# A change to a kernel

A Trainium2 kernel in raw Bass. Each change is traced through the code before it is run; then its result is given, and at the end why.

## The inputs

From the reference program:

~~~python
kernel_name = 'mk_seq_preln_d1_jaxref_r4_06a885'
_drawn_inputs = setup_inputs
def setup_inputs(seed: int=0):
    np.random.seed(seed)
    _w = jnp.asarray
    def _L0_attn_setup():
        import jax, jax.numpy as jnp
        import numpy as np
        D_MODEL = 256
        H = 4
        DK = 128
        DV = 64
        EPS = 1e-05
        SCALE = DK ** (-0.5)
        def _delta_rule(q, k, v, beta):
            b = q.shape[0]
            qt = jnp.moveaxis(q, 1, 0)
            kt = jnp.moveaxis(k, 1, 0)
            vt = jnp.moveaxis(v, 1, 0)
            bt = jnp.moveaxis(beta, 1, 0)
            S0 = jnp.zeros((b, H, DK, DV), q.dtype)
            def step(S, inp):
                q_t, k_t, v_t, b_t = inp
                pred = jnp.einsum('bhk,bhkv->bhv', k_t, S)
                delta = (v_t - pred) * b_t[..., None]
                S = S + k_t[..., :, None] * delta[..., None, :]
                o_t = jnp.einsum('bhk,bhkv->bhv', q_t, S)
                return (S, o_t)
            _, o = jax.lax.scan(step, S0, (qt, kt, vt, bt))
            return jnp.moveaxis(o, 0, 1)
        key = jax.random.key(seed)
        ks = jax.random.split(key, 8)
        w = lambda k, i, o: jax.random.normal(k, (i, o), jnp.float32) * 2.0 ** (-2.5) * (6.0 / (i + o)) ** 0.5 * 2
        return {'x': jax.random.normal(ks[0], (2, 1024, D_MODEL), jnp.float32), 'Wq': w(ks[1], D_MODEL, H * DK), 'Wk': w(ks[2], D_MODEL, H * DK), 'Wv': w(ks[3], D_MODEL, H * DV), 'Wb': w(ks[4], D_MODEL, H), 'Wg': w(ks[5], D_MODEL, H * DV), 'Wo': w(ks[6], H * DV, D_MODEL), 'norm_w': jnp.ones((DV,), jnp.float32)}
    _L0_attn_in = _L0_attn_setup()
    def _L0_ffn_setup():
        import jax, jax.numpy as jnp
        import numpy as np
        B, S, D, E, K = (4, 512, 256, 8, 2)
        H = 4 * D
        key = jax.random.key(seed)
        k0, k1, k2, k3 = jax.random.split(key, 4)
        x = jax.random.normal(k0, (B, S, D), dtype=jnp.float32)
        router_w = jax.random.normal(k1, (E, D), dtype=jnp.float32) * 0.02
        w1 = jax.random.normal(k2, (E, H, D), dtype=jnp.float32) * 0.02
        w2 = jax.random.normal(k3, (E, D, H), dtype=jnp.float32) * 0.02
        return {'x': x, 'router_w': router_w, 'w1': w1, 'w2': w2}
    _L0_ffn_in = _L0_ffn_setup()
    _d = {'L0_attn_x': _L0_attn_in['x'], 'L0_attn_Wq': _L0_attn_in['Wq'], 'L0_attn_Wk': _L0_attn_in['Wk'], 'L0_attn_Wv': _L0_attn_in['Wv'], 'L0_attn_Wb': _L0_attn_in['Wb'], 'L0_attn_Wg': _L0_attn_in['Wg'], 'L0_attn_Wo': _L0_attn_in['Wo'], 'L0_attn_norm_w': _L0_attn_in['norm_w'], 'L0_ffn_router_w': _L0_ffn_in['router_w'], 'L0_ffn_w1': _L0_ffn_in['w1'], 'L0_ffn_w2': _L0_ffn_in['w2']}
    _x0 = _d['L0_attn_x']
    _d['L0_attn_x'] = jax.random.normal(jax.random.fold_in(jax.random.key(seed), 1), (8, 512, 256), dtype=_x0.dtype)
    del _x0
    return _d
def setup_inputs(seed=0):
    import zlib
    import numpy as np
    out = dict(_drawn_inputs(seed))
    spreads = {'L0_attn_norm_w': (1.0, 0.2)}
    factors = {}
    for name, (base, spread) in spreads.items():
        noise = np.random.default_rng([zlib.crc32(name.encode()), seed]).standard_normal(out[name].shape)
        drawn = base * np.exp(spread * noise) if base else spread * noise
        out[name] = jnp.asarray(drawn.astype(out[name].dtype))
    for name, factor in factors.items():
        out[name] = (out[name] * factor).astype(out[name].dtype)
    return out
~~~

## The kernel

This version passes the check below. Parts that the changes do not touch are left out, as marked.

~~~python
import concourse.bass as bass
from concourse import mybir
from contextlib import ExitStack
P = 128
B, N, D = 8, 512, 256
H, DK, DV = 4, 128, 64
E, HID = 8, 1024
T = B * N // P
C = N // P
KC = D // P
KH = HID // P
EPS = 1e-5
PE_TOK = 2 * P
REGION = B * N + PE_TOK
SPARE = E * REGION
ROWS = SPARE + PE_TOK
RW = D + 4
# ... lines 18 to 26 left out
W_SCALE = 256.0
H_SCALE = 64.0
PIECE = 2 * E * HID // T
def build(nc, x, wq, wk, wvg, wb, wo, norm_w, router, w1, w2, fconst, iconst, out):
# ... lines 31 to 33 left out
    with ctx:
        def sb(name, shape, dt=fp32):
            return ctx.enter_context(nc.sbuf_tensor(name, shape, dt))
        def sem(name):
            return ctx.enter_context(nc.semaphore(name))
        routed = nc.dram_tensor("routed_rows", [ROWS, RW], fp32, kind="Internal").ap()
# ... lines 40 to 62 left out
        ident = fc[:, 0:128]
# ... lines 64 to 72 left out
        x_s = sb("x_s", [P, C, D])
# ... lines 74 to 89 left out
        X = sb("X", [P, 2, H, P], fp16)
        XT = sb("XT", [P, 2, H, P], fp16)
# ... lines 92 to 95 left out
        S = sb("S", [P, H, DV])
# ... lines 97 to 100 left out
        rowA = sb("rowA", [P, 2 * C, RW])
        xn2T = sb("xn2T", [P, KC, P])
        wst = sb("wst", [P, PIECE])
# ... lines 104 to 119 left out
        first = sb("first", [P, C, E])
# ... lines 121 to 123 left out
        rbase = sb("rbase", [P, C, E])
        pos = sb("pos", [P, C, E])
        slot = sb("slot", [P, 2, C], i32)
# ... lines 127 to 172 left out
        s_wsh = sem("attention_weight_hi")
        s_wsl = sem("attention_weight_lo")
        s_x = [sem(f"x_loaded{c}") for c in range(C)]
# ... lines 176 to 182 stand in the diff
        pool_engine = nc.gpsimd
        s_xn = sem("xn_ready")
        s_xnTp = sem("xnT_in_psum")
# ... lines 186 to 212 left out
        s_Xi = sem("inverse_initialised")
# ... lines 214 to 246 left out
        s_xn2 = sem("xn2_ready")
# ... lines 248 to 258 left out
        s_scat = [sem(f"rows_scattered{c}") for c in range(C)]
# ... lines 260 to 263 left out
        s_dve = sem("dve_step")
# ... lines 265 to 276 left out
        def up_to(eng, s, per, t, k):
            b, c = t
            value = b * (per * C) + (per * c + k)
            if not (isinstance(value, int) and value <= 0):
                eng.wait_ge(s, value)
        def hold(eng):
            eng.sem_inc(s_held[eng is pool_engine])
        def before_(t, n):
            return (t[0], t[1] - n)
        def after_(t, n=1):
            return (t[0], t[1] + n)
# ... lines 288 to 301 left out
        def level_mask(lev, transposed, heads):
            m = mask_s[:, 2 * lev + transposed, :].rearrange("p (n s) -> p n s", s=1 << lev).unsqueeze(1)
            return m.broadcast_to([P, heads, 64 >> lev, 1 << lev])
        def col(ap, n):
            return ap.unsqueeze(2).broadcast_to([P, ap.shape[1], n])
        @block.sync
        def _(sp):
# ... lines 309 to 313 left out
            sp.dma_start(x_s[:, 0, :], x[0, :, :]).then_inc(s_x[0], 16)
            for dst, src in early + late:
                sp.dma_start(dst, src).then_inc(s_const, 16)
# ... lines 317 to 341 stand in the diff
            sp.dma_start(table_f_dram, tab_f[:, 0:1]).then_inc(s_tabd, 16)
            sp.wait_ge(s_tabd, 32)
            up_to(sp, s_ops, 1, (B - 1, C - 1), 1)
            sp.dma_start(tab[0:1, :], table_dram.rearrange("p n -> (p n)").unsqueeze(0)).then_inc(s_tab, 16)
            sp.dma_start(experts_b[:, 0:P], table_f_dram.rearrange("p n -> (p n)").partition_broadcast(P)).then_inc(s_tab, 16)
            sp.wait_ge(s_tab, 32)
            sp.wait_ge(s_pads, 16 * PADS)
            for c in range(C):
                sp.wait_ge(s_scat[c], 32 * B + 16)
            def load_rows(i, q):
                row = sp.value_load(tab[0:1, bass.ds(i * 8 + (2 * q + 1), 1)], min_val=0, max_val=SPARE)
                sp.dma_start(xg[:, q % 4, :, :], routed[bass.ds(row, PE_TOK), :].rearrange("(a p) n -> p a n", p=P))\
# ... lines 354 to 356 left out
            def expert_body(i, last):
                for q in range(4):
# ... lines 359 to 361 left out
                    if not (isinstance(value, int) and value <= 0):
                        sp.wait_ge(s_yrow, value)
                    load_rows(i, q + 3)
            expert_body(0, False)
            with sp.Fori(1, MAXT // 4 - 1) as i:
# ... lines 367 to 369 left out
        def _(pool):
# ... lines 371 to 374 left out
            def rsqrt(dst, src, n):
                return pool.tensor_tensor(dst, src, half_neg[:, 0:n], ALU.pow)
            def ln1(t):
                up_to(pool, s_mv, 1, t, 1)
                rsqrt(rstd[:, :], mv[:, 1:2], 1).then_inc(s_rstd, 1)
            def kscale_(t):
                up_to(pool, s_karg, 1, t, 1)
# ... lines 382 to 390 stand in the diff
                else:
                    n = PIECE // D
                    at = bass.ds(b * (C * n) + c * n, n)
                    lo, hi, src = w2_s[:, at, 1, :], w2_s[:, at, 0, :], wst[:, :].rearrange("p (m n) -> p m n", n=D)
                pool.tensor_tensor(lo, src, hi, ALU.subtract).then_inc(s_wlo, 1)
            def low_parts(t):
# ... lines 397 to 402 left out
            def l_low(t):
                up_to(pool, s_rps, 1, before_(t, 1), 1)
                up_to(pool, s_Lh, 1, t, 1)
                pool.tensor_tensor(Ll[:, :, :], nL, Lh[:, t[1] % 2, :, :], ALU.subtract).then_inc(s_Ll, 1)
            def epilogue(t):
                up_to(pool, s_oarg, 1, t, 1)
                rsqrt(ors[:, :], oarg[:, :], H).then_inc(s_ors, 1)
# ... lines 410 to 423 stand in the diff
            pool.memset(rowA[:, C:2 * C, :], 0.0).then_inc(s_spare, 1)
            pool.wait_ge(s_spare, 1)
            pool.tensor_scalar(rowA[:, C:2 * C, D + 3], rowA[:, C:2 * C, D + 3], lane, float(B * N), ALU.add, ALU.add).then_inc(s_spare, 1)
            pool.wait_ge(s_spare, 2)
            for c in range(C):
                part = c % 2 * 64
                pool.dma_start(routed[SPARE + 64 * c:SPARE + 64 * (c + 1), :], rowA[part:part + 64, C + c, :]).then_inc(s_scat[c], 16)
            def body(b, par, first, last):
# ... lines 432 to 458 stand in the diff
                    pool.indirect_dma_start(
                        out=routed, out_offset=bass.IndirectOffsetOnAxis(ap=pad_idx[:, a, e:e + 1], axis=0),
                        in_=zrow[:, :], in_offset=None).then_inc(s_pads, 16)
            pool.dma_start(out[B * N:B * N + P, :], zrow[:, 0:D]).then_inc(s_pads, 16)
            pool.wait_ge(s_pads, 16 * PADS)
            for c in range(C):
                pool.wait_ge(s_x1out[c], 16 * B)
            def accumulate(i, q):
                pool.wait_ge(s_yrow, i * 4 + (q + 1))
                for a in range(2):
# ... lines 469 to 471 left out
                    hold(pool)
                    pool.indirect_dma_start(
                        out=out, out_offset=bass.IndirectOffsetOnAxis(ap=yidx[:, q, a:a + 1], axis=0),
                        in_=yrow[:, q % 2, a, :], in_offset=None, compute_op=ALU.add).then_inc(s_acc, 16)
# ... lines 476 to 482 left out
        def _(act):
            def evac(dst, src, scale=1.0):
                return act.activation(dst, src, ACT.Copy, scale=scale)
            def xnT_evac(t):
# ... lines 487 to 489 left out
                evac(xnT[:, 0, :, :].rearrange("p k n -> p (k n)"), p_xnT).then_inc(s_xnTs, 1)
            def k_square(t):
                up_to(act, s_karg, 1, before_(t, 1), 1)
                up_to(act, s_Ll, 1, before_(t, 1), 1)
                up_to(act, s_kps, 1, t, 1)
                for h in range(H):
                    act.activation(sq[:, h, :], p_kv[:, h * DK:(h + 1) * DK], ACT.Square, accum_out=ks[:, h:h + 1]).then_inc(s_ksq, 1)
            def beta_exp(t):
                up_to(act, s_karg, 1, before_(t, 1), 1)
                up_to(act, s_bps, 1, t, 1)
                act.activation(eb[:, :], p_beta, ACT.Exp, scale=-1.0 / A_SCALE).then_inc(s_eb, 1)
            def q_evac(t):
                up_to(act, s_ops, 1, before_(t, 2), 1)
                up_to(act, s_qps, 1, t, 1)
                act.activation(KQ[:, t[1] % 2, 0, :, 1, :], p_q, ACT.Copy, scale=Q_SCALE).then_inc(s_qs, 1)
            def kT_evac(t):
                up_to(act, s_kTp, 1, t, 1)
                evac(KQ[:, t[1] % 2, 0, :, 0, :], p_kT).then_inc(s_kTs, 1)
            def kprime_hi(t):
                up_to(act, s_ops, 1, before_(t, 1), 1)
                up_to(act, s_kp, 1, t, 1)
                evac(Kp_s[:, 0, :, :], Kp[:, t[1] % 2, :, :]).then_inc(s_kh, 1)
            def scores_hi(t):
                up_to(act, s_ops, 1, before_(t, 1), 1)
                up_to(act, s_AT, 2, t, 2)
                evac(AT_s[:, 0, :, :], AT[:, t[1] % 2, :, :]).then_inc(s_ATh, 1)
            def r_hi(t):
                up_to(act, s_wps, 1, before_(t, 1), 1)
                up_to(act, s_r, 1, t, 1)
                evac(R_s[:, 0, :, :], Vp[:, t[1] % 2, :, :], R_SCALE).then_inc(s_rh, 1)
            def state_hi(t):
                up_to(act, s_s, 1, t, 1)
                evac(S_s[:, 0, :, :], S[:, :, :], S_SCALE).then_inc(s_sh, 1)
# ... lines 523 to 527 left out
            def l_high(t):
# ... lines 529 to 531 left out
                evac(Lh[:, t[1] % 2, :, :], nL).then_inc(s_Lh, 1)
            def y_evac(t, lev):
                up_to(act, s_yps, 7, t, lev + 1)
                evac(even(Y[:, :, :], lev), packed(p_y, lev)).then_inc(s_ys, 1)
            def r_evac(t):
                up_to(act, s_zps, 1, before_(t, 1), 1)
                up_to(act, s_rps, 1, t, 1)
                evac(ER[:, :, :], p_r).then_inc(s_er, 1)
            def w_evac(t):
                up_to(act, s_ops, 1, before_(t, 1), 1)
                up_to(act, s_s, 1, before_(t, 1), 1)
                up_to(act, s_wps, 1, t, 1)
                evac(W_s[:, 0, :, :], p_p).then_inc(s_ws, 1)
            def o_square(t):
                up_to(act, s_oTp, 1, before_(t, 1), 1)
                up_to(act, s_ops, 1, t, 1)
# ... lines 548 to 559 stand in the diff
            def xn2T_evac(t):
                up_to(act, s_xn2Tp, 1, t, 1)
                evac(xn2T[:, :, :].rearrange("p k n -> p (k n)"), p_xn2T).then_inc(s_xn2Ts, 1)
            def split_hi(b, c, q):
                act.wait_ge(s_w[q], b * (16 * C) + 16 * (c + 1))
                if q == 0:
                    dst, src = w1_hi[:, bass.ds(b * (C * PIECE) + c * PIECE, PIECE)], wst[:, :]
                else:
# ... lines 568 to 574 stand in the diff
            def route_exp(b):
                act.wait_ge(s_rd, b + 1)
                act.activation(r8[1][:, :, :], r8[0][:, :, :], ACT.Exp).then_inc(s_rexp, 1)
            act.wait_ge(s_const, 16 * CONST_LOADS)
            act.wait_ge(s_init, 2)
            evac(wb_s[:, 0, :, :], wb_in[:, :, :], A_SCALE)
# ... lines 581 to 585 left out
            beta_exp((0, 0))
            k_square((0, 0))
# ... lines 588 to 594 stand in the diff
                    t = (b, c)
                    front, epi = not (last and c == C - 1), not (first and c == 0)
# ... lines 597 to 634 stand in the diff
                        l_high(nxt)
                    split_hi(b, c, 1)
            sequences(act, body)
# ... lines 638 to 647 stand in the diff
            route_exp(B - 1)
            def xT_hi(i, q):
# ... lines 650 to 652 left out
                evac(xTh[:, q % 2, :, :], p_gT).then_inc(s_gTh, 1)
            def hidden(i, q):
                for m in range(4):
# ... lines 656 to 660 left out
                    act.activation(hf[:, m, :], p_h[m][:, :], ACT.Gelu, scale=1.0 / W_SCALE).then_inc(s_gelu, 1)
                    act.wait_ge(s_gelu, i * 16 + (4 * q + m + 1))
                    evac(hhi[:, q % 2, 2 * m:2 * m + 2, :], hf[:, m, :].rearrange("p (m n) -> p m n", m=2),
# ... lines 664 to 678 left out
        def _(pe):
# ... lines 680 to 698 left out
            def k_proj(t, k):
                if k == 0:
                    up_to(pe, s_gs, 1, before_(t, 1), 1)
                last = split_mm(p_kv, xnT_of, lambda part, k: wk_s[:, part, k, :], k)
                if k == KC - 1:
                    last.then_inc(s_kps, 1)
# ... lines 705 to 711 left out
            def q_proj(t, a):
# ... lines 713 to 719 left out
            def k_transposes(t):
# ... lines 721 to 726 left out
            def vg_proj(t, k):
                up_to(pe, s_kp, 1, t, 1)
                last = split_mm(p_kv, xnT_of, lambda part, k: wvg_s[:, part, k, :], k)
                if k == KC - 1:
                    last.then_inc(s_vgps, 1)
            def gram(t, a, ranked=None):
# ... lines 733 to 740 left out
            def y_make(t, lev):
# ... lines 742 to 750 left out
            def x_make(t, lev):
# ... lines 752 to 782 left out
            def w_make(t):
                for s in (s_rh, s_rl, s_z):
                    up_to(pe, s, 1, t, 1)
                for h in range(H):
                    last = product(p_p[:, h, :], (XT[:, t[1] % 2, h, :], dXT[:, h, :]), parts(R_s, h))
                last.then_inc(s_wps, 1)
            def out_state(t):
                up_to(pe, s_z, 1, t, 1)
                for h in range(H):
                    product(p_o[:, h, :], kq(t, h, 1), parts(S_s, h), h == 0, False, skip_group_check=True)
            def state_make(t):
# ... lines 794 to 799 left out
            def out_chunk(t):
# ... lines 801 to 817 left out
            def xn2T_make(t, row, beta_tile=None):
# ... lines 819 to 826 left out
            def logits_make(t):
                up_to(pe, s_xn2Ts, 1, t, 1)
                for k in range(KC):
                    last = mm(p_lg, xn2T[:, k, :], router_s[:, k, :], k == 0, k == KC - 1)
                last.then_inc(s_lgps, 1)
# ... lines 832 to 838 left out
            t0 = (0, 0)
            xnT_make(t0)
            pe.wait_ge(s_wsh, 1)
            pe.wait_ge(s_wsl, 1)
            beta_proj(t0)
            k_proj(t0, 0)
            k_proj(t0, 1)
            pe.wait_ge(s_wsh, 4)
            pe.wait_ge(s_wsl, 4)
            q_proj(t0, 0)
            q_proj(t0, 1)
            k_transposes(t0)
            vg_proj(t0, 0)
            vg_proj(t0, 1)
            gram(t0, 0)
            gram(t0, 1)
            def body(b, par, first, last):
                for c in range(C):
                    t = (b, c)
                    front, epi = not (last and c == C - 1), not (first and c == 0)
# ... lines 859 to 929 stand in the diff
            logits_make(last_tile)
            rank(B - 1)
            pe.wait_ge(s_tab, 32)
            pe.wait_ge(s_whi, 2 * T)
            pe.wait_ge(s_wlo, 2 * T)
            pe.wait_ge(s_slot, B)
            def xT_make(i, q):
# ... lines 937 to 939 left out
                for a in range(2):
                    for k in range(KC):
                        last = pe.transpose(p_gT[:, k, a * P:(a + 1) * P], xg[:, q % 4, a, k * P:(k + 1) * P], ident)
                last.then_inc(s_gTp, 1)
            def expert_of(i, q):
                return pe.value_load(tab[0:1, bass.ds(i * 8 + 2 * q, 1)], min_val=0, max_val=E - 1)
            def up(i, q):
# ... lines 947 to 950 left out
                for m in range(KH):
                    if m % 2 == 0 and not (isinstance(i, int) and i * 4 + q < 1):
                        pe.wait_ge(s_gelu, i * 16 + (4 * (q - 1) + m // 2 + 1))
                    dst = p_h[m // 2][:, (m % 2) * PE_TOK:(m % 2 + 1) * PE_TOK]
# ... lines 955 to 991 left out
        def _(dve):
# ... lines 993 to 997 left out
            def settled():
                dve.wait_ge(s_dve, Own.base + Own.n)
# ... lines 1000 to 1002 left out
            def ln1_stats(t):
                b, c = t
                dve.wait_ge(s_x[c % C], (b + c // C) * 16 + 16)
# ... lines 1006 to 1009 left out
            def ln1(t):
                up_to(dve, s_rstd, 1, t, 1)
                up_to(dve, s_xnTp, 1, before_(t, 1), 1)
                dve.tensor_scalar(xn[:, :], x_s[:, t[1] % C, :], mv[:, 0:1], rstd[:, 0:1],
                                  ALU.subtract, ALU.mult).then_inc(s_xn, 1)
# ... lines 1015 to 1020 left out
            def oT_low(t):
                up_to(dve, s_oTs, 1, t, 1)
                dve.tensor_tensor(oT[:, 1, :, :].rearrange("p k n -> p (k n)"), p_oT,
                                  oT[:, 0, :, :].rearrange("p k n -> p (k n)"), ALU.subtract).then_inc(s_oTl, 1)
            def kT_low(t):
                up_to(dve, s_kTs, 1, t, 1)
                kT = KQ[:, t[1] % 2, :, :, 0, :]
                dve.tensor_tensor(kT[:, 1, :, :], p_kT, kT[:, 0, :, :], ALU.subtract).then_inc(s_kTl, 1)
            def q_low(t):
                up_to(dve, s_qs, 1, t, 1)
                qT = KQ[:, t[1] % 2, :, :, 1, :]
                dve.scalar_tensor_tensor(qT[:, 1, :, :], p_q, Q_SCALE, qT[:, 0, :, :], ALU.mult, ALU.subtract).then_inc(s_ql, 1)
            def k_norm(t):
# ... lines 1034 to 1038 left out
            def k_prime(t):
                up_to(dve, s_ops, 1, before_(t, 2), 1)
                up_to(dve, s_kscale, 1, t, 1)
                dve.tensor_tensor(Kp[:, t[1] % 2, :, :], p_kv.rearrange("p (h n) -> p h n", h=H),
                                  col(kscale[:, 0:H], DK), ALU.mult).then_inc(s_kp, 1)
            def v_gate(t):
# ... lines 1045 to 1052 left out
            def masked_l(t):
# ... lines 1054 to 1058 left out
            def masked_scores(t):
                up_to(dve, s_ops, 1, before_(t, 2), 1)
                for a in range(2):
                    dve.tensor_tensor(AT[:, t[1] % 2, 2 * a:2 * a + 2, :], p_gram[a][:, :, 1, :],
                                      causal.unsqueeze(1).broadcast_to([P, 2, P]), ALU.mult).then_inc(s_AT, 1)
            def level_zero_t(t):
# ... lines 1065 to 1069 left out
            def level_zero(t):
                up_to(dve, s_yps, 7, t, 1)
                hold(dve)
                dve.copy_predicated(even(X[:, t[1] % 2, :, :], 0), level_mask(0, 0, H), packed(p_y, 0)).then_inc(s_xup, 1)
            def level_update(t, lev):
# ... lines 1075 to 1078 left out
                dve.copy_predicated(odd(XT[:, par, :, :], lev), level_mask(lev, 1, H), packed(p_xt, lev)).then_inc(s_xup, 1)
            def correct(t):
                up_to(dve, s_wps, 1, before_(t, 1), 1)
                up_to(dve, s_zps, 1, t, 1)
                dve.tensor_tensor(dXT[:, :, :], p_r, XT[:, t[1] % 2, :, :], ALU.add).then_inc(s_z, 1)
            def r_make(t):
                up_to(dve, s_pps, 1, t, 1)
                r = Vp[:, t[1] % 2, :, :]
                dve.scalar_tensor_tensor(r, p_p, -1.0 / (K_SCALE * S_SCALE), r, ALU.mult, ALU.add).then_inc(s_r, 1)
# ... lines 1088 to 1092 left out
            def w_low(t):
                up_to(dve, s_ws, 1, t, 1)
                dve.tensor_tensor(W_s[:, 1, :, :], p_p, W_s[:, 0, :, :], ALU.subtract).then_inc(s_wl, 1)
            def state_low(t):
                up_to(dve, s_sh, 1, t, 1)
                dve.scalar_tensor_tensor(S_s[:, 1, :, :], S[:, :, :], S_SCALE, S_s[:, 0, :, :],
                                         ALU.mult, ALU.subtract).then_inc(s_sl, 1)
            def state(t):
# ... lines 1101 to 1107 left out
            def o_scale(t):
                up_to(dve, s_osq, 4, t, 4)
                dve.tensor_scalar(oarg[:, :], osum[:, :], O_SCALE ** 2 / DV, O_SCALE ** 2 * EPS, ALU.mult, ALU.add).then_inc(s_oarg, 1)
            def o_norm(t):
                up_to(dve, s_ors, 1, t, 1)
                link(dve.tensor_tensor(osq[:, :, :], p_o, col(ors[:, :], DV), ALU.mult))
                dve.tensor_tensor(osq[:, :, :], osq[:, :, :], gs[:, t[1] % 2, :, :], ALU.mult).then_inc(s_on, 1)
            def residual(t):
# ... lines 1116 to 1121 stand in the diff
                link(dve.bn_aggr(mv2[:, :], st6b[:, :]))
                dve.tensor_scalar(mv2[:, 1:2], mv2[:, 1:2], EPS, None, ALU.add).then_inc(s_mv2, 1)
            def ln2(t, row, scattered):
                if scattered is not None:
                    dve.wait_ge(s_scat[t[1] % C], scattered)
                up_to(dve, s_rstd2, 1, t, 1)
                dve.tensor_scalar(rowA[:, row, 0:D], x_s[:, t[1] % C, :], mv2[:, 0:1], rstd2[:, 0:1],
                                  ALU.subtract, ALU.mult).then_inc(s_xn2, 1)
            def logits_copy(t):
                up_to(dve, s_lgps, 1, t, 1)
                dve.tensor_copy(logits[:, t[1] % C, :], p_lg).then_inc(s_lg, 1)
            def weight_lo(n, parts, src):
                dve.wait_ge(s_wsh, n + 1)
                return dve.scalar_tensor_tensor(parts[:, 1, :, :], src, A_SCALE, parts[:, 0, :, :], ALU.mult, ALU.subtract)
            def route_masks(b, par):
                diff, ex, a0, a1, a2, a3 = r8[0:6]
                m1, tm, m2, ssum, g1, g2, g2s, tm2, gd = r1
                rows = rowA[:, par * C:(par + 1) * C, :]
                pref_c = pref.unsqueeze(1).broadcast_to([P, C, E])
                dve.wait_ge(s_lg, b * C + C)
                step(dve.tensor_reduce(m1[:, :], logits[:, :, :], AX.X, ALU.max))
# ... lines 1143 to 1165 left out
                dve.tensor_tensor(both[:, :, :], first[:, :, :], second[:, :, :], ALU.add).then_inc(s_both, 1)
# ... lines 1167 to 1179 left out
            def route_slots(b, scattered):
                dve.wait_ge(s_rank, b + 1)
                step(dve.tensor_copy(rbase[:, 0, :], run[:, :]))
                for c in range(C):
                    yield
                    dst = rbase[:, c + 1, :] if c < C - 1 else run[:, :]
                    step(dve.tensor_tensor(dst, rbase[:, c, :], p_tot[:, c * E:(c + 1) * E], ALU.add))
# ... lines 1187 to 1191 left out
                for k, m in enumerate((first, second)):
                    step(dve.tensor_tensor(r8[6 + k][:, :, :], pos[:, :, :], m[:, :, :], ALU.mult))
                yield
                for k in range(2):
                    step(dve.tensor_reduce(r1[k][:, :], r8[6 + k][:, :, :], AX.X, ALU.add))
                yield
                for c in range(C):
                    dve.wait_ge(s_scat[c], scattered)
                step(dve.tensor_copy(slot[:, 0, :], r1[0][:, :]))
                dve.tensor_copy(slot[:, 1, :], r1[1][:, :]).then_inc(s_slot, 1)
                yield
            def on(gen):
                if gen is not None:
                    settled()
                    next(gen, None)
            def all_of(gen):
                for _ in gen:
                    settled()
            dve.wait_ge(s_const, 16 * CONST_LOADS)
            dve.wait_ge(s_init, 2)
            step(dve.tensor_scalar(negI[:, :], ident, -1.0, None, ALU.mult))
            step(dve.tensor_scalar(before_neg, before_neg, -K_SCALE ** -2, None, ALU.mult))
# ... lines 1214 to 1217 left out
            t0 = (0, 0)
            ln1_stats(t0)
            ln1(t0)
            weight_lo(0, wb_s, wb_in[:, :, :])
            weight_lo(0, wk_s, wk_in).then_inc(s_wsl, 1)
            xnT_low(t0)
            ln1_stats((0, 1))
            ln1((0, 1))
            weight_lo(1, wvg_s, wvg_in).then_inc(s_wsl, 1)
            weight_lo(2, wq_s, wq_in).then_inc(s_wsl, 1)
            weight_lo(3, wo_s, wo_in).then_inc(s_wsl, 1)
            k_norm(t0)
# ... lines 1230 to 1236 stand in the diff
                gen = None
                for c in range(C):
                    t = (b, c)
# ... lines 1240 to 1325 stand in the diff
            first_n = Own.n
            with dve.Fori(0, (B - 2) // 2) as pair:
                for n, par in enumerate((1, 0)):
                    Own.base, Own.n = pair * (2 * per_seq) + (first_n + n * per_seq), 0
                    body(pair * 2 + (1 + n), par, False, False)
                    assert Own.n == per_seq, Own.n
# ... lines 1332 to 1348 stand in the diff
            all_of(route_slots(B - 1, 32 * (B - 1) + 16))
            cnt, ntf, cum, prev, ge, oneh, rw, tmp = t8
            settled()
            step(dve.memset(zrow[:, 0:D + 3], 0.0))
            step(dve.tensor_scalar(zrow[:, D + 3:D + 4], lane, float(B * N), None, ALU.add))
# ... lines 1354 to 1367 left out
            step(dve.tensor_reduce(tab_f[:, 0:1], ge[:, 0:E - 1], AX.X, ALU.add))
            link(dve.tensor_reduce(cnt[:, 0:1], rw[:, :], AX.X, ALU.add))
# ... lines 1370 to 1443 left out
def kernel(**inputs):
# ... lines 1445 to 1449 left out
    w1 = g["L0_ffn_w1"].transpose(2, 0, 1).reshape(KC, P, T // KC, PIECE).transpose(0, 2, 1, 3).reshape(T, P, PIECE)
    w2 = g["L0_ffn_w2"].transpose(2, 0, 1).reshape(KH, P, T // KH, PIECE).transpose(0, 2, 1, 3).reshape(T, P, PIECE)
# ... lines 1452 to 1466 left out
~~~

## The check

Each version is built for the chip and then run in the instruction-level simulator with its race detector on. The run must end, and the outputs must be finite and agree with the reference within bounds. A version can fail by a data race, a semaphore race, a deadlock, NaN or inf, wrong values, a read of memory that it has not written, or a refusal by the build. The simulator fills memory that was never written with NaN and refuses most reads of bytes that still belong to an earlier tile.

## Change 1, to the kernel above

~~~diff
--- before.py
+++ after.py
@@ -176,7 +176,6 @@
         s_x1out = [sem(f"x1_stored{c}") for c in range(C)]
         s_w = [sem(f"w_loaded{q}") for q in range(2)]
         s_whi = sem("w_hi_ready")
-        s_wscaled = sem("w_scaled")
         s_wlo = sem("w_lo_ready")
         s_init = sem("buffers_initialised")
         s_held = [sem("vector_waits_held"), sem("pool_waits_held")]
@@ -317,25 +316,27 @@
             assert len(early + late) == CONST_LOADS
             for n, (dst, src) in enumerate(weights):
                 sp.dma_start(dst, src.rearrange("(k p) n -> p k n", p=P)).then_inc(s_wload[n], 16)
-            for c in range(1, 3):
+            for c in range(1, C):
                 sp.dma_start(x_s[:, c, :], x[c, :, :]).then_inc(s_x[c], 16)
             def store(b, c):
                 up_to(sp, s_res, 1, (b, c), 1)
                 sp.dma_start(out[bass.ds((b * C + c) * P, P), :], x_s[:, c % C, :]).then_inc(s_x1out[c % C], 16)
+            def piece(b, c, q):
+                up_to(sp, s_wlo, 2, (b, c), q)
+                sp.dma_start(wst[:, :], (w1, w2)[q][bass.ds(b * C + c, 1), :, :].rearrange("a p n -> p (a n)")).then_inc(s_w[q], 16)
             def body(b, par, first, last):
                 for c in range(C):
-                    for q, src in enumerate((w1, w2)):
-                        up_to(sp, s_wlo, 2, (b, c), q)
-                        sp.dma_start(wst[:, :], src[bass.ds(b * C + c, 1), :, :].rearrange("a p n -> p (a n)")).then_inc(s_w[q], 16)
-                    if not (first and c == 0):
-                        store(b, c - 1)
-                    if not (last and c >= 1):
-                        if not (first and c == 0):
-                            sp.wait_ge(s_x1out[(c - 1) % C], b * 16 + (16 if c else 0))
-                            up_to(sp, s_xn2, 1, (b, c - 1), 1)
-                        d = (c + 3) % C
-                        sp.dma_start(x_s[:, d, :], x[bass.ds(b * C + (c + 3), 1), :, :].rearrange("a p n -> p (a n)")).then_inc(s_x[d], 16)
+                    piece(b, c, 0)
+                    if not (first and c < 2):
+                        store(b, c - 2)
+                        if not (last and c >= 2):
+                            d = (c + 2) % C
+                            sp.wait_ge(s_x1out[d], b * 16 + (16 if c >= 2 else 0))
+                            up_to(sp, s_xn2, 1, (b, c - 2), 1)
+                            sp.dma_start(x_s[:, d, :], x[bass.ds(b * C + (c + 2), 1), :, :].rearrange("a p n -> p (a n)")).then_inc(s_x[d], 16)
+                    piece(b, c, 1)
             sequences(sp, body)
+            store(B - 1, C - 2)
             store(B - 1, C - 1)
             sp.wait_ge(s_tail, 1)
             sp.dma_start(table_dram, tab_i[:, :]).then_inc(s_tabd, 16)
@@ -382,9 +383,6 @@
                 rsqrt(kscale[:, :], karg[:, :], 2 * H).then_inc(s_kscale, 1)
             def split_lo(b, c, q):
                 pool.wait_ge(s_whi, b * (2 * C) + (2 * c + q + 1))
-                hold(pool)
-                pool.tensor_scalar(wst[:, :], wst[:, :], W_SCALE, None, ALU.mult).then_inc(s_wscaled, 1)
-                pool.wait_ge(s_wscaled, b * (2 * C) + (2 * c + q + 1))
                 if q == 0:
                     at = bass.ds(b * (C * PIECE) + c * PIECE, PIECE)
                     lo, hi, src = w1_lo[:, at], w1_hi[:, at], wst[:, :]
@@ -410,14 +408,13 @@
             def epilogue2(t):
                 up_to(pool, s_mv2, 1, t, 1)
                 rsqrt(rstd2[:, :], mv2[:, 1:2], 1).then_inc(s_rstd2, 1)
-            def scatter(b, par):
+            def scatter(b, par, c):
                 pool.wait_ge(s_slot, b + 1)
                 hold(pool)
-                for c in range(C):
-                    for k in range(2):
-                        pool.indirect_dma_start(
-                            out=routed, out_offset=bass.IndirectOffsetOnAxis(ap=slot[:, k, c:c + 1], axis=0),
-                            in_=rowA[:, par * C + c, :], in_offset=None).then_inc(s_scat[c], 16)
+                for k in range(2):
+                    pool.indirect_dma_start(
+                        out=routed, out_offset=bass.IndirectOffsetOnAxis(ap=slot[:, k, c:c + 1], axis=0),
+                        in_=rowA[:, par * C + c, :], in_offset=None).then_inc(s_scat[c], 16)
             ln1((0, 0))
             ln1((0, 1))
             kscale_((0, 0))
@@ -432,27 +429,35 @@
                 for c in range(C):
                     t = (b, c)
                     front, epi = not (last and c == C - 1), not (first and c == 0)
+                    routed_now = c == 3 and not first
+                    l_low(t)
+                    if epi:
+                        low_parts(before_(t, 1))
                     if epi and not (first and c == 1):
                         epilogue2(before_(t, 2))
-                    l_low(t)
-                    if epi:
-                        low_parts(before_(t, 1))
+                    if routed_now:
+                        scatter(b - 1, 1 - par, 1)
                     if front:
                         kscale_(after_(t))
                     split_lo(b, c, 0)
+                    if routed_now:
+                        scatter(b - 1, 1 - par, 2)
+                    if epi:
+                        epilogue(before_(t, 1))
+                    split_lo(b, c, 1)
                     if not (last and c >= C - 2):
                         ln1(after_(t, 2))
-                    if epi:
-                        epilogue(before_(t, 1))
-                    split_lo(b, c, 1)
-                    if c == 3 and not first:
-                        scatter(b - 1, 1 - par)
+                    if routed_now:
+                        scatter(b - 1, 1 - par, 3)
+                    if c == 2 and not first:
+                        scatter(b - 1, 1 - par, 0)
             sequences(pool, body)
+            low_parts((B - 1, C - 1))
             epilogue2((B - 1, C - 2))
-            low_parts((B - 1, C - 1))
             epilogue((B - 1, C - 1))
             epilogue2((B - 1, C - 1))
-            scatter(B - 1, 1)
+            for c in range(C):
+                scatter(B - 1, 1, c)
             pool.wait_ge(s_tail, 1)
             for e in range(E):
                 for a in range(2):
@@ -548,12 +553,9 @@
                 for h in range(H):
                     act.activation(osq[:, h, :], p_o[:, h, :], ACT.Square, scale=1.0 / O_SCALE,
                                    accum_out=osum[:, h:h + 1]).then_inc(s_osq, 1)
-            def init_inverse(t):
-                par = t[1] % 2
-                ident_h = ident.unsqueeze(1).broadcast_to([P, H, P])
+            def init_inverse(t, which):
                 up_to(act, s_wps, 1, before_(t, 2), 1)
-                evac(X[:, par, :, :], ident_h).then_inc(s_Xi, 1)
-                evac(XT[:, par, :, :], ident_h).then_inc(s_Xi, 1)
+                evac(which[:, t[1] % 2, :, :], ident.unsqueeze(1).broadcast_to([P, H, P])).then_inc(s_Xi, 1)
             def oT_evac(t):
                 up_to(act, s_oTp, 1, t, 1)
                 evac(oT[:, 0, :, :].rearrange("p k n -> p (k n)"), p_oT).then_inc(s_oTs, 1)
@@ -568,7 +570,8 @@
                     n = PIECE // D
                     dst = w2_s[:, bass.ds(b * (C * n) + c * n, n), 0, :]
                     src = wst[:, :].rearrange("p (m n) -> p m n", n=D)
-                evac(dst, src, W_SCALE).then_inc(s_whi, 1)
+                evac(dst, src, W_SCALE)
+                evac(wst[:, :], wst[:, :], W_SCALE).then_inc(s_whi, 1)
             def weight_hi(n, dst, src):
                 act.wait_ge(s_wload[n], 16)
                 evac(dst, src, A_SCALE).then_inc(s_wsh, 1)
@@ -588,7 +591,8 @@
             q_evac((0, 0))
             kT_evac((0, 0))
             tanh_g((0, 0))
-            init_inverse((0, 0))
+            init_inverse((0, 0), X)
+            init_inverse((0, 0), XT)
             l_high((0, 0))
             def body(b, par, first, last):
                 for c in range(C):
@@ -597,38 +601,39 @@
                     nxt, prv = after_(t), before_(t, 1)
                     if epi:
                         r_evac(prv)
-                        r_hi(prv)
                     if front:
                         xnT_evac(nxt)
                     y_evac(t, 1)
-                    if front:
-                        beta_exp(nxt)
-                    if epi:
+                    if epi:
+                        r_hi(prv)
                         kprime_hi(prv)
                         scores_hi(prv)
                     y_evac(t, 2)
+                    if epi:
+                        w_evac(prv)
+                    split_hi(b, c, 0)
+                    y_evac(t, 3)
+                    if c == 2 and not first:
+                        route_exp(b - 1)
+                    if front:
+                        beta_exp(nxt)
+                        k_square(nxt)
+                        init_inverse(nxt, X)
+                    y_evac(t, 4)
+                    if front:
+                        q_evac(nxt)
+                    if epi:
+                        o_square(prv)
                     if epi and not (first and c == 1):
                         xn2T_evac(before_(t, 2))
-                    if epi:
-                        w_evac(prv)
-                    y_evac(t, 3)
-                    if front:
-                        k_square(nxt)
-                    if c == 2 and not first:
-                        route_exp(b - 1)
-                    y_evac(t, 4)
-                    split_hi(b, c, 0)
-                    if front:
-                        q_evac(nxt)
-                    if epi:
-                        o_square(prv)
                     y_evac(t, 5)
-                    if front:
-                        init_inverse(nxt)
+                    if epi:
+                        state_hi(prv)
+                    if front:
+                        init_inverse(nxt, XT)
                         kT_evac(nxt)
                     y_evac(t, 6)
                     if epi:
-                        state_hi(prv)
                         oT_evac(prv)
                     if front:
                         tanh_g(nxt)
@@ -638,10 +643,10 @@
             last_tile = (B - 1, C - 1)
             r_evac(last_tile)
             r_hi(last_tile)
-            xn2T_evac(before_(last_tile, 1))
             kprime_hi(last_tile)
             scores_hi(last_tile)
             w_evac(last_tile)
+            xn2T_evac(before_(last_tile, 1))
             o_square(last_tile)
             oT_evac(last_tile)
             xn2T_evac(last_tile)
@@ -859,71 +864,70 @@
                     nxt, prv = after_(t), before_(t, 1)
                     if epi:
                         residual_make(prv)
+                    y_make(t, 0)
+                    if epi:
                         p_make(prv)
-                    y_make(t, 0)
                     if front:
                         xnT_make(nxt)
                     y_make(t, 1)
                     if epi:
                         correction_make(prv)
+                    x_make(t, 1)
+                    y_make(t, 2)
+                    if epi:
+                        w_make(prv)
+                    x_make(t, 2)
+                    if front:
+                        k_proj(nxt, 0)
+                        k_proj(nxt, 1)
+                    if epi:
+                        out_state(prv)
+                    y_make(t, 3)
                     if front:
                         beta_proj(nxt)
-                    x_make(t, 1)
-                    if front:
-                        k_proj(nxt, 0)
-                    y_make(t, 2)
+                    x_make(t, 3)
+                    if front:
+                        q_proj(nxt, 0)
+                    if epi:
+                        state_make(prv)
+                        out_chunk(prv)
+                    y_make(t, 4)
+                    if front:
+                        q_proj(nxt, 1)
+                    x_make(t, 4)
                     if epi and not (first and c == 1):
                         xn2T_make(before_(t, 2), (par * C + c - 2) % (2 * C), nxt if front else None)
-                    if epi:
-                        w_make(prv)
-                    x_make(t, 2)
-                    if front:
-                        k_proj(nxt, 1)
-                    y_make(t, 3)
+                    y_make(t, 5)
+                    x_make(t, 5)
+                    if front:
+                        k_transposes(nxt)
                     if epi and not (first and c == 1):
                         logits_make(before_(t, 2))
-                    x_make(t, 3)
-                    if front:
-                        q_proj(nxt, 0)
-                    if epi:
-                        out_state(prv)
-                    y_make(t, 4)
-                    if epi:
-                        state_make(prv)
-                    x_make(t, 4)
-                    if front:
-                        q_proj(nxt, 1)
-                    if epi:
-                        out_chunk(prv)
-                    if c == 3 and not first:
+                    y_make(t, 6)
+                    if front:
+                        vg_proj(nxt, 0)
+                    if c == 2 and not first:
                         rank(b - 1)
-                    y_make(t, 5)
-                    if front:
-                        k_transposes(nxt)
-                    x_make(t, 5)
-                    if front:
-                        vg_proj(nxt, 0)
-                    y_make(t, 6)
+                    x_make(t, 6)
                     if epi:
                         oT_make(prv)
-                    x_make(t, 6)
                     if front:
                         vg_proj(nxt, 1)
                         gram(nxt, 0)
-                        gram(nxt, 1, b if c == 3 and not first else None)
+                        gram(nxt, 1, b if c == 2 and not first else None)
                     if epi:
                         wo_make(prv)
             sequences(pe, body)
             last_tile = (B - 1, C - 1)
             residual_make(last_tile)
             p_make(last_tile)
-            xn2T_make(before_(last_tile, 1), 2 * C - 2)
             correction_make(last_tile)
-            logits_make(before_(last_tile, 1))
             w_make(last_tile)
             out_state(last_tile)
             state_make(last_tile)
             out_chunk(last_tile)
+            xn2T_make(before_(last_tile, 1), 2 * C - 2)
+            logits_make(before_(last_tile, 1))
             oT_make(last_tile)
             wo_make(last_tile)
             xn2T_make(last_tile, 2 * C - 1)
@@ -1116,6 +1120,8 @@
                 up_to(dve, s_wops, 1, t, 1)
                 s_ = t[1] % C
                 dve.scalar_tensor_tensor(x_s[:, s_, :], p_wo, 1.0 / A_SCALE, x_s[:, s_, :], ALU.mult, ALU.add).then_inc(s_res, 1)
+            def ln2_stats(t):
+                s_ = t[1] % C
                 up_to(dve, s_res, 1, t, 1)
                 link(dve.bn_stats(st6b[:, :], x_s[:, s_, :]))
                 hold(dve)
@@ -1230,7 +1236,6 @@
             k_prime(t0)
             q_low(t0)
             kT_low(t0)
-            v_gate(t0)
             masked_l(t0)
             masked_scores(t0)
             def body(b, par, first_, last_):
@@ -1240,86 +1245,90 @@
                     front, epi = not (last_ and c == C - 1), not (first_ and c == 0)
                     nxt, prv = after_(t), before_(t, 1)
                     front2 = not (last_ and c >= C - 2)
-                    level_zero_t(t)
-                    if epi:
-                        r_make(prv)
-                    level_zero(t)
+                    epi2 = epi and not (first_ and c == 1)
                     if c == 2 and not first_:
                         gen = route_masks(b - 1, 1 - par)
-                    on(gen)
+                    level_zero_t(t)
+                    on(gen)
+                    level_zero(t)
+                    on(gen)
+                    if epi:
+                        r_make(prv)
                     if front:
                         xnT_low(nxt)
+                    on(gen)
                     if epi:
                         r_low(prv)
                     on(gen)
                     if epi:
                         correct(prv)
-                    if epi and not (first_ and c == 1):
+                    on(gen)
+                    level_update(t, 1)
+                    on(gen)
+                    v_gate(t)
+                    on(gen)
+                    if epi2:
+                        residual(before_(t, 2))
+                    on(gen)
+                    level_update(t, 2)
+                    on(gen)
+                    if epi:
+                        w_low(prv)
+                    on(gen)
+                    if epi2:
+                        ln2_stats(before_(t, 2))
+                    on(gen)
+                    level_update(t, 3)
+                    on(gen)
+                    if front:
+                        k_norm(nxt)
+                    if epi:
+                        state(prv)
+                    on(gen)
+                    if epi2:
                         ln2(before_(t, 2), (par * C + c - 2) % (2 * C), None if first_ or c < 2 else (b - 1) * 32 + 16)
                     on(gen)
-                    level_update(t, 1)
-                    on(gen)
-                    level_update(t, 2)
-                    on(gen)
-                    if epi:
-                        w_low(prv)
-                    on(gen)
-                    if front:
-                        k_norm(nxt)
-                    on(gen)
-                    level_update(t, 3)
-                    on(gen)
-                    if epi and not (first_ and c == 1):
+                    level_update(t, 4)
+                    on(gen)
+                    if front:
+                        q_low(nxt)
+                    on(gen)
+                    if front:
+                        k_prime(nxt)
+                    on(gen)
+                    if epi:
+                        o_scale(prv)
+                    on(gen)
+                    level_update(t, 5)
+                    if gen is not None:
+                        all_of(gen)
+                    if front:
+                        kT_low(nxt)
+                    if epi:
+                        state_low(prv)
+                    if c == 2 and not first_:
+                        gen = route_slots(b - 1, (b - 1) * 32 + 16)
+                        on(gen)
+                    if epi:
+                        o_norm(prv)
+                    on(gen)
+                    if epi2:
                         logits_copy(before_(t, 2))
+                    on(gen)
+                    level_update(t, 6)
+                    on(gen)
+                    if epi:
+                        oT_low(prv)
                     if front2:
                         ln1_stats(after_(t, 2))
-                    on(gen)
-                    level_update(t, 4)
-                    on(gen)
-                    if front:
-                        k_prime(nxt)
-                    if epi:
-                        state(prv)
-                    on(gen)
-                    if front:
-                        q_low(nxt)
-                    on(gen)
-                    if epi:
-                        o_scale(prv)
-                    on(gen)
-                    level_update(t, 5)
-                    if c == 3 and not first_:
-                        gen = route_slots(b - 1, (b - 1) * 32 + 16)
-                    on(gen)
-                    if front:
-                        kT_low(nxt)
-                    on(gen)
-                    if epi:
-                        o_norm(prv)
-                    on(gen)
-                    if front2:
-                        ln1(after_(t, 2))
-                    on(gen)
-                    if epi:
-                        state_low(prv)
-                    on(gen)
-                    level_update(t, 6)
-                    on(gen)
-                    if epi:
-                        oT_low(prv)
-                    on(gen)
-                    if front:
-                        masked_l(nxt)
-                        masked_scores(nxt)
-                    on(gen)
-                    if front:
-                        v_gate(nxt)
-                    on(gen)
-                    if epi:
-                        residual(prv)
                     if gen is not None:
                         all_of(gen)
                         gen = None
+                    if front:
+                        masked_l(nxt)
+                        masked_scores(nxt)
+                    if front2:
+                        ln1(after_(t, 2))
             start = Own.n
             body(0, 0, True, False)
             per_seq = OWN_PER_SEQ
@@ -1332,17 +1341,21 @@
             Own.base, Own.n = first_n + (B - 2) * per_seq, 0
             body(B - 1, 1, False, True)
             last_tile = (B - 1, C - 1)
+            before_last = before_(last_tile, 1)
             r_make(last_tile)
             r_low(last_tile)
-            ln2(before_(last_tile, 1), 2 * C - 2, 32 * (B - 2) + 16)
             correct(last_tile)
-            logits_copy(before_(last_tile, 1))
+            residual(before_last)
+            ln2_stats(before_last)
             w_low(last_tile)
+            ln2(before_last, 2 * C - 2, 32 * (B - 2) + 16)
             state(last_tile)
             o_scale(last_tile)
+            logits_copy(before_last)
             o_norm(last_tile)
             oT_low(last_tile)
             residual(last_tile)
+            ln2_stats(last_tile)
             ln2(last_tile, 2 * C - 1, 32 * (B - 2) + 16)
             logits_copy(last_tile)
             all_of(route_masks(B - 1, 1))
~~~

### Trace

1. The hunks, in order.
 - `s_wscaled` goes.
 - SP: x loads `range(1, C)`; `piece` split; store and reload lag two tiles (`s_x1out`, `s_xn2`, `x_s`).
 - Pool: the scale of `wst` leaves `split_lo`; `scatter` becomes per c; order changes.
 - ACT: `init_inverse` is split; `split_hi` scales `wst` in place; evacuations are reordered.
 - PE: `p_make`, `beta_proj`, `k_proj`, `out_state`, `xn2T_make`, `logits_make` and `rank` move; `rank` goes to c==2.
 - DVE: `residual` and `ln2_stats` are split and delayed; `v_gate` moves into the tile; route generators are reslotted; tail changes.

2. Does any wait on `s_wscaled` survive? The only printed inc and wait are both in `split_lo`, and both go. Its `hold(pool)` goes too; hold only increments `s_held`, whose waits, if any, are in lines left out.

3. Is `wst` ordered? ACT runs `evac(dst, src, W_SCALE)`, then `evac(wst, wst, W_SCALE).then_inc(s_whi, 1)`. The second writes what the first read, and no wait stands between them. Pool waits `s_whi >= b*8 + 2c + q + 1`, reads scaled `wst` and the high part, and increments `s_wlo`. SP's `piece` waits `s_wlo` at 8b+2c+q before the next overwrite. For (0,0): 0, then 1; for (3,2,1): 29. Each load follows Pool's read, hence ACT's write. The arithmetic is still `256*w - hi`. No race between engines appears.

4. Do the `x_s` slots line up? Prologue loads 0..3. At b=0,c=2: store(0,0), d=0, wait `s_x1out[0] >= 16`, wait `s_xn2 >= 1`, load x[4] into slot 0. At b=1,c=0: store of tile 2, d=2, wait 16, load x[6]. At b=1,c=2: d=0, wait 32, load x[8]. In the last body c=0,1 load x[30], x[31]; c=2,3 load none, and stores of (7,2),(7,3) follow. `ln1_stats((b,c+2))` waits `(b + (c+2)//4)*16+16`, matching. `ln2` is the last printed reader of the slot and `s_xn2` covers it. This closes.

5. Could SP stop the weights for ever? `piece(b,c,1)` follows the `s_xn2` wait for t-2. `ln2(t-2)` on DVE follows `level_update(t,3)` and `state(prv)`, needing Pool `epilogue2(t-2)`, which stands before `kscale_` and `split_lo`. ACT's `split_hi(b,c,1)` is at the tile's end, so nothing before `ln2` needs it. DVE `ln1(t+2)` needs Pool `ln1`, after `split_lo(b,c,1)`, after ACT `l_high(nxt)`, which needs `masked_l(nxt)`; DVE now places `masked_l` before `ln1(t+2)`. No cycle.

6. Does `v_gate` without a prologue call leave `k_proj` waiting? `k_proj(nxt,0)` waits `s_gs` for t. DVE runs `v_gate(t)` after `level_update(t,1)`; PE issues `k_proj(nxt,0)` after `x_make(2)`. `tanh_g(t)` ran in the prologue or the previous tile. `tanh_g(nxt)` follows `vg_proj(nxt)`, which follows `k_proj(nxt)`, which followed `s_gs(t)`. Reuse is ordered.

7. Tile order across engines, t in the middle. `r_make(prv)` now follows `level_zero(t)`, and PE puts `y_make(t,0)` before `p_make(prv)`: consistent. `k_norm` follows level 3; ACT `k_square` follows `y_evac(3)`, which needs no later DVE work. `q_low` precedes level 5; `q_evac` follows `y_evac(4)`. `state_low` and `kT_low` precede level 6; `state_hi` and `kT_evac` follow `y_evac(5)`. `o_scale` needs `o_square`, before `xn2T_evac`, which needs PE `xn2T_make` after `x_make(4)`. All point forwards.

8. Does `s_Xi` keep its meaning? Still X then XT, two per tile, each with the `s_wps` wait of t-2. `w_evac(prv)` already passed that value before `init_inverse(nxt, X)`, and `w_make` is PE's last printed user of that parity. Safe on printed lines.

9. Route path at c==2. `logits_copy` for (b-1,3) ran at c=1, so `s_lg >= 4b` is met. `route_exp` follows `y_evac(t,3)`, which presumably needs level 2. DVE has eight `on(gen)` calls before level 2, against four formerly. Could the wait for `s_rexp` fall within those eight and hang? The generator body is mostly left out; its chain of first maximum, mask, second maximum, mask and sum to `both` is long, but the yields cannot be counted. This remains open as a possibility.

10. Rank. PE `rank(b-1)` is after `y_make(6)` and before `x_make(6)`. DVE finishes `route_masks` before `kT_low`, then the first `route_slots` step waits `s_rank` before `logits_copy` and level 6. Level 6 needs `x_make(6)`, after `rank`: no cycle. `logits_copy` overwrites `logits[:,0,:]` only after the masks finish. `gram(nxt,1,b)` follows; its ranked wait can be met since DVE ends `route_slots` before `masked_l(nxt)`.

11. Scatter counts. Spare rows give 16 per `s_scat[c]`, each sequence 32. `route_slots(b-1, (b-1)*32+16)` waits for the scatters of b-2 before rewriting `slot`; `ln2` at c>=2 waits the same value for its row. Pool issues c=0 at tile 2's end and c=1,2,3 during tile 3, each after `s_slot >= b`. For b=1 the target is 16, the spare stores; for b=7, 208; the tail reaches 272 = 32*8+16. The counts agree.

12. PSUM with the delayed `residual`. `wo_make(prv)` ends tile t; `residual(prv)` now reads `p_wo` after `v_gate` of the following tile, while PE may issue `residual_make`, `p_make`, `xnT_make` and up to `out_state`. Would one of these share the bank? The skill's PSUM page says a shared bank with a write and a read on two engines collides. The bank map and several PE waits are left out, so this cannot be settled. `rank` after `k_transposes` raises the same question for `p_tot` beside `p_kT`. `beta_proj` versus `p_xn2T` keeps its handshake through `nxt`.

13. Tail: `residual(before_last)`, stats, `ln2`, then PE `xn2T_make` after `out_chunk`; ACT takes `xn2T_evac` after `w_evac`, before `o_square`. DVE `ln2` precedes `state` and `o_scale`, with Pool `low_parts` before `epilogue2`; consistent.

14. Weighed up: every printed count and engine order agrees, and no certain fault is met. The riskiest new access is the late read of `p_wo`; its printed data order is `up_to(dve, s_wops, 1, t, 1)`, while its bank neighbours stay unseen. The generator's early slots come next. The forecast is a pass, with a PSUM race as the main alternative.

Verdict before the run: it passes the check (chance of passing: 66 in 100).

### Result

The version failed with a data race.

~~~text
RaceCondition: Single-core race (core 0)
READ(rbase) without proper synchronization with prior op WRITE(rbase) which is DVE instruction #1710, but this READ is only synchronized with DVE instructions through #1707.
Prior Instruction I-14138 : DVE TensorTensor wait:S[dve_step]>=480 out=[dt.float32@rbase_set+24:[[32, 128], [1, 8]]] in=[dt.float32@rbase_set+16:[[32, 128], [1, 8]], dt.float32@ps6_set+48:[[512, 128], [1, 8]]] op=AluOpType.add  update:S[dve_step]++1
Current Instruction I-14141 : DVE TensorTensor out=[dt.float32@run_set:[[8, 128], [1, 8]]] in=[dt.float32@rbase_set+24:[[32, 128], [1, 8]], dt.float32@ps6_set+56:[[512, 128], [1, 8]]] op=AluOpType.add  update:S[dve_step]++1
~~~

## Trying a fix

The message names two DVE additions of `route_slots`. With E = 8, I-14138 writes `rbase[:, 3, :]` (offset 24), and I-14141 reads it to form `run`. The writer, #1710, carries the `dve_step` wait of 480; the reader carries none and is covered only through #1707. The change starts `route_slots` before `o_norm`. Its four `on(gen)` calls issue, in order, the `run` copy and `rbase` rows 1, 2 and 3. Then `all_of(gen)` resumes the generator: its `for` calls `next` first and `settled()` only afterwards. A wait is needed before that first resumption. `all_of` is the place because the moved `route_masks` also goes from `on(gen)` through `level_update(t, 5)` into it, with the same gap if any work remains.

~~~diff
--- before.py
+++ after.py
@@ -1212,4 +1212,5 @@
                     next(gen, None)
             def all_of(gen):
+                settled()
                 for _ in gen:
                     settled()
~~~

Before `run` is formed, DVE now waits for the count that includes the write of `rbase[:, 3, :]`; later resumptions already had such waits. The counted increments come from earlier DVE instructions, so no cycle appears, and `settled()` adds nothing to `Own.n`, so the per-sequence assertion holds. Calls on fresh generators gain only a harmless wait. The remaining risk is a fault hidden behind this one, such as `p_tot` handling or the tail, whose lines are partly left out. Chance of passing: 77 in 100.

The patched version passed the check.

The run confirms that the unordered read of `rbase` is gone; the patched version was not run on a chip. The added wait cures the fault and gives up no part of the change. DVE waits once more at every entry to `all_of`, which fresh generators do not need. The handover of `route_masks` gets the same wait; most of its body is left out and no run tested it alone, so a fault there is not proven.

## Why change 1 failed

The message and the Trainium skill's Vector engine page give the rule: issue order on that engine does not make a read after write safe. Before the change, nine `on` calls followed the creation of `route_slots`, so all four additions had a wait. The page also measured that one intervening Vector instruction removes the stale read, and `oT_low` stands between here, so harm on a chip is unclear.

The trace in hindsight. No step tested the wait discipline of the reslotted generators. Step 9 counted `on(gen)` calls only to look for a hang. Step 10 wrote that "DVE ends `route_slots` before `masked_l(nxt)`", which is true of the issue order, but it did not ask whether `all_of` waits before its first piece as `on` does. Both bodies and the yield in the `for c in range(C)` loop are printed, so counting the calls places the handover between c = 2 and c = 3.

Step 14's "no certain fault is met" was therefore false: a wait was missing between two dependent instructions of one engine. The printed lines show the place. The body of `step` is left out, so that it only counts and does not wait has to be inferred from the use of `settled()` in `on` and `all_of`; the message bears this out. The open questions of steps 9 (hang) and 12 (bank conflict on `p_wo`) are not faults that the simulator found: the repair leaves those lines alone and the patched version passed.

To carry over. When a change alters how many generator pieces are issued through one helper before another drains the rest, count the yields to see which pair of pieces falls on the handover. If the second depends on the first, check that some wait orders them, such as one in the drainer before its first piece. The same holds for any two dependent instructions of one engine that get their wait from a helper.
